# A change to a kernel

A Trainium2 kernel in Tile. Each change is traced through the code before it is run; then its result is given, and at the end why.

## The inputs

From the reference program:

~~~python
kernel_name = 'mk_prb_d1_jaxref_r4_ac90a2'
_drawn_inputs = setup_inputs
def setup_inputs(seed: int=0):
    np.random.seed(seed)
    _w = jnp.asarray
    def _L0_attn_setup():
        import jax, jax.numpy as jnp
        import numpy as np
        EMBED_DIM = 256
        NUM_HEADS = 16
        HEAD_DIM = EMBED_DIM // NUM_HEADS
        B, T = (2, 512)
        key = jax.random.key(seed)
        ks = jax.random.split(key, 7)
        s = 0.02
        return {'x': jax.random.normal(ks[0], (B, T, EMBED_DIM), dtype=jnp.float32), 'Wq': jax.random.normal(ks[1], (EMBED_DIM, EMBED_DIM), dtype=jnp.float32) * s, 'bq': jax.random.normal(ks[2], (EMBED_DIM,), dtype=jnp.float32) * s, 'Wkv': jax.random.normal(ks[3], (2 * HEAD_DIM, EMBED_DIM), dtype=jnp.float32) * s, 'bkv': jax.random.normal(ks[4], (2 * HEAD_DIM,), dtype=jnp.float32) * s, 'Wo': jax.random.normal(ks[5], (EMBED_DIM, EMBED_DIM), dtype=jnp.float32) * s, 'bo': jax.random.normal(ks[6], (EMBED_DIM,), dtype=jnp.float32) * s}
    _L0_attn_in = _L0_attn_setup()
    def _L0_ffn_setup():
        import jax, jax.numpy as jnp
        import numpy as np
        from jax import lax
        TOP_K = 1
        key = jax.random.key(seed)
        ks = jax.random.split(key, 9)
        B, N, C = (4, 512, 256)
        E, L, R = (6, 100, 16)
        return {'feats': jax.random.normal(ks[0], (B, N, C), jnp.float32), 'A': jax.random.normal(ks[1], (E, L, R), jnp.float32) * 0.05, 'B': jax.random.normal(ks[2], (E, R, C), jnp.float32) * 0.05, 'w_gate': jax.random.normal(ks[3], (C, E), jnp.float32) * 0.02, 'wt_w': jax.random.normal(ks[4], (C, C), jnp.float32) * (1.0 / np.sqrt(C)), 'wt_b': jax.random.normal(ks[5], (C,), jnp.float32) * 0.01, 'wd_w': jax.random.normal(ks[6], (C, C), jnp.float32) * (1.0 / np.sqrt(C)), 'wd_b': jax.random.normal(ks[7], (C,), jnp.float32) * 0.01, 'scale': jnp.full((1,), 0.001, jnp.float32)}
    _L0_ffn_in = _L0_ffn_setup()
    _d = {'L0_attn_x': _L0_attn_in['x'], 'L0_attn_Wq': _L0_attn_in['Wq'], 'L0_attn_bq': _L0_attn_in['bq'], 'L0_attn_Wkv': _L0_attn_in['Wkv'], 'L0_attn_bkv': _L0_attn_in['bkv'], 'L0_attn_Wo': _L0_attn_in['Wo'], 'L0_attn_bo': _L0_attn_in['bo'], 'L0_ffn_A': _L0_ffn_in['A'], 'L0_ffn_B': _L0_ffn_in['B'], 'L0_ffn_w_gate': _L0_ffn_in['w_gate'], 'L0_ffn_wt_w': _L0_ffn_in['wt_w'], 'L0_ffn_wt_b': _L0_ffn_in['wt_b'], 'L0_ffn_wd_w': _L0_ffn_in['wd_w'], 'L0_ffn_wd_b': _L0_ffn_in['wd_b'], 'L0_ffn_scale': _L0_ffn_in['scale']}
    _x0 = _d['L0_attn_x']
    _d['L0_attn_x'] = jax.random.normal(jax.random.fold_in(jax.random.key(seed), 1), (16, 512, 256), dtype=_x0.dtype)
    del _x0
    return _d
def setup_inputs(seed=0):
    import zlib
    import numpy as np
    out = dict(_drawn_inputs(seed))
    spreads = {}
    factors = {'L0_attn_Wq': 8.0,
     'L0_attn_bq': 8.0,
     'L0_attn_Wkv': 8.0,
     'L0_attn_bkv': 8.0,
     'L0_attn_Wo': 8.0,
     'L0_attn_bo': 5.436,
     'L0_ffn_A': 8.0,
     'L0_ffn_B': 8.0,
     'L0_ffn_w_gate': 8.0,
     'L0_ffn_wt_w': 8.0,
     'L0_ffn_wt_b': 8.0,
     'L0_ffn_wd_w': 8.0,
     'L0_ffn_wd_b': 8.0}
    for name, (base, spread) in spreads.items():
        noise = np.random.default_rng([zlib.crc32(name.encode()), seed]).standard_normal(out[name].shape)
        drawn = base * np.exp(spread * noise) if base else spread * noise
        out[name] = jnp.asarray(drawn.astype(out[name].dtype))
    for name, factor in factors.items():
        out[name] = (out[name] * factor).astype(out[name].dtype)
    return out
~~~

## The kernel

This version passes the check below.

~~~python
from contextlib import ExitStack
import concourse.bass as bass
import concourse.tile as tile
from concourse import bass_isa, mybir
from concourse.masks import make_identity
from concourse._compat import with_exitstack
F32 = mybir.dt.float32
FR = mybir.dt.float32r
BF = mybir.dt.bfloat16
AF = mybir.ActivationFunctionType
ALU = mybir.AluOpType
AX = mybir.AxisListType
PSUM = bass.MemoryType.PSUM
DRAM = bass.MemoryType.DRAM
NEG = -3.0e38
EXP_ZERO = -87.33654475
LOG_EPS = -15.942385152878742
@with_exitstack
def tile_kernel(ctx, tc, x, Wq, bq, Wkv, bkv, Wo, bo, A, B, w_gate, wt_w, wt_b, wd_w, wd_b, scale, out):
    nc = tc.nc
    ctx.enter_context(tc.manual_schedule())
    NB, T, C = x.shape
    E, L, R = A.shape
    H, D = 16, 16
    ER = E * R
    KR = 7 * D
    KS = KR + 3
    NU = ER + 2
    NM = C + 2
    NE = C + E + 2 * D
    HT = T // 2
    SL = 32
    nc.scalar.preload_act_table_set("natural_log_exp_and_others")
    const = ctx.enter_context(tc.tile_pool(name="const", bufs=1))
    dram = ctx.enter_context(tc.tile_pool(name="dram", bufs=3, space=DRAM))
    sb1 = ctx.enter_context(tc.tile_pool(name="sb1", bufs=1))
    sb2 = ctx.enter_context(tc.tile_pool(name="sb2", bufs=2))
    sb3 = ctx.enter_context(tc.tile_pool(name="sb3", bufs=3))
    ps_s = ctx.enter_context(tc.tile_pool(name="ps_s", bufs=2, space=PSUM))
    ps_o = ctx.enter_context(tc.tile_pool(name="ps_o", bufs=1, space=PSUM))
    ps_m = ctx.enter_context(tc.tile_pool(name="ps_m", bufs=3, space=PSUM))
    def bank(name):
        return ps_m.tile([128, 512], F32, tag="m", name=name)
    def mm3(ps, a, b, first=True, last=True):
        (a1, a2), (b1, b2) = a, b
        nc.tensor.matmul(ps, a1, b1, start=first, stop=False)
        nc.tensor.matmul(ps, a1, b2, start=False, stop=False)
        nc.tensor.matmul(ps, a2, b1, start=False, stop=last)
    def split(eng, p1, p2, src):
        eng.tensor_scalar(p1, src, 1.0, 0.0, ALU.mult, ALU.add)
        eng.tensor_tensor(p2, src, p1.bitcast(F32), ALU.subtract)
    def split3(parts, src, tmp):
        g = nc.gpsimd
        g.tensor_scalar(parts[:, 0], src, 1.0, 0.0, ALU.mult, ALU.add)
        g.tensor_tensor(tmp, src, parts[:, 0], ALU.subtract)
        g.tensor_scalar(parts[:, 1], tmp, 1.0, 0.0, ALU.mult, ALU.add)
        g.tensor_tensor(parts[:, 2], tmp, parts[:, 1], ALU.subtract)
    def at(pair, *idx):
        return (pair[0][idx], pair[1][idx])
    ALL = slice(None)
    def cols(t, n=128):
        return slice(t * n, t * n + n)
    scr = [sb3.tile([128, 2, 2, C], F32, tag="P", bufs=4, name=f"scr{i}") for i in range(4)]
    def load(shape, src, name, t=None):
        if t is None:
            t = const.tile(shape, F32, name=name)
        nc.sync.dma_start(t, src)
        return t
    xts = {}
    def load_x(b):
        xts[b] = sb2.tile([128, 4, C], F32, tag="xt", name=f"xt{b}")
        nc.sync.dma_start(xts[b], x[b].rearrange("(q p) c -> p q c", p=128))
    load_x(0)
    wq_s = load(None, Wq.rearrange("(j p) c -> p j c", p=128), None, scr[0][:, 0])
    bq_s = load([128, 2], bq.rearrange("(j p) -> p j", p=128), "bq_s")
    wd_s = load(None, wd_w.rearrange("(j p) c -> p j c", p=128), None, scr[0][:, 1])
    sc_s = load([128, 1], scale.unsqueeze(0).to_broadcast([128, 1]), "sc_s")
    wkv_s = load([2 * D, C], Wkv, "wkv_s")
    e1f = scr[3].rearrange("p a b c -> p (a b c)")[:, 0 : 2 * NE].rearrange("p (k e) -> p k e", k=2)
    nc.sync.dma_start(e1f[:, :, C : C + E], w_gate.rearrange("(k p) e -> p k e", p=128))
    kvb_s = load([128, 1, 2 * D], bkv.unsqueeze(0).unsqueeze(0).to_broadcast([128, 1, 2 * D]), "kvb_s")
    b_s = load([ER, C], B.rearrange("e r c -> (e r) c"), "b_s")
    a_s = load([L, E, R], A.rearrange("e l r -> l e r"), "a_s")
    wt_s = load(None, wt_w.rearrange("(j p) c -> p j c", p=128), None, scr[1][:, 0])
    yT = const.tile([128, 2, NU], F32, name="yT")
    mrow = const.tile([1, NM], F32, name="mrow")
    nc.sync.dma_start(mrow[:, 0:C], wd_b.unsqueeze(0))
    wo_s = load(None, Wo.rearrange("(j p) c -> p j c", p=128), None, scr[1][:, 1])
    bo_s = load([1, C], bo.unsqueeze(0), "bo_s")
    ident = const.tile([128, 128], F32, name="ident")
    make_identity(nc, ident)
    ident_b = const.tile([128, 128], BF, name="ident_b")
    nc.vector.tensor_copy(ident_b, ident)
    def fr_pair(shape, name):
        return (const.tile(shape, FR, name=name + "1"), const.tile(shape, FR, name=name + "2"))
    def tsplit(pair, src):
        nc.scalar.copy(pair[0], src)
        nc.vector.tensor_tensor(pair[1], src, pair[0].bitcast(F32), ALU.subtract)
    wq = fr_pair([128, 2, C], "wq")
    bqs = const.tile([128, 2], F32, name="bqs")
    desc = const.tile([128, 1, E], F32, name="desc")
    mlo = const.tile([128, 1], F32, name="mlo")
    mhi = const.tile([128, 1], F32, name="mhi")
    zw = fr_pair([128, 2, ER], "zw")
    bT = const.tile([128, 2, ER], F32, name="bT")
    e1w = fr_pair([128, 2, NE], "e1w")
    wo = fr_pair([128, 2, C], "wo")
    aT = fr_pair([ER, L], "aT")
    gw = fr_pair([L, NU], "gw")
    mw = fr_pair([NU, NM], "mw")
    bo3 = const.tile([3, C], BF, name="bo3")
    one3 = const.tile([3, 128], BF, name="one3")
    NK = 3
    kst = [const.tile([128, T + HT], BF, name=f"kst{i}") for i in range(NK)]
    vts = [const.tile([128, 4, 3 * D], F32, name=f"vt{i}") for i in range(NK)]
    def prep_q():
        for ck in range(2):
            p = bank(f"pwq{ck}")
            for j in range(2):
                nc.tensor.transpose(p[:, cols(j)], wq_s[:, j, cols(ck)], ident)
            tsplit(at(wq, ALL, ck), p[:, 0:C])
        nc.vector.tensor_scalar(bqs, bq_s, 0.25, None, ALU.mult)
    def prep_e():
        for ck in range(2):
            p = bank(f"pwd{ck}")
            for j in range(2):
                nc.tensor.transpose(p[:, cols(j)], wd_s[:, j, cols(ck)], ident)
            nc.tensor.transpose(p[:, C : C + 2 * D], wkv_s[:, cols(ck)], ident[: 2 * D, : 2 * D])
            nc.vector.tensor_scalar(e1f[:, ck, 0:C], p[:, 0:C], sc_s, None, ALU.mult)
            nc.scalar.copy(e1f[:, ck, C + E : NE], p[:, C : C + 2 * D])
        split(nc.vector, e1w[0], e1w[1], e1f)
    def prep_kv():
        for i in range(NK):
            nc.gpsimd.memset(kst[i][96:128], 1.0)
            nc.gpsimd.memset(vts[i], 1.0)
        for e in range(E):
            nc.gpsimd.memset(desc[:, :, e : e + 1], float(E - e))
        iv = ident.rearrange("p (j e d) -> p e j d", e=2, d=16)
        nc.vector.tensor_reduce(mlo, iv[:, 0], AX.XY, ALU.add)
        nc.vector.tensor_reduce(mhi, iv[:, 1], AX.XY, ALU.add)
    def prep_z():
        p = bank("pzw")
        for ck in range(2):
            nc.tensor.transpose(p[:, ck * ER : ck * ER + ER], b_s[:, cols(ck)], ident[:ER, :ER])
        for ck in range(2):
            tsplit(at(zw, ALL, ck), p[:, ck * ER : ck * ER + ER])
        nc.scalar.copy(bT.rearrange("p k e -> p (k e)"), p[:, 0 : 2 * ER])
        p = bank("paT")
        av = a_s.rearrange("l e r -> l (e r)")
        nc.tensor.transpose(p[:ER, :L], av, ident[:L, :L])
        tsplit(aT, p[:ER, :L])
        gf = const.tile([L, NU], F32, name="gf")
        nc.vector.tensor_copy(gf[:, 0:ER], av)
        nc.vector.memset(gf[:, ER:NU], 1.0)
        nc.vector.memset(gf[0:1, 0 : ER + 1], 0.0)
        split(nc.vector, gw[0], gw[1], gf)
    def prep_m():
        wtT = scr[2][:, 1]
        for ck in range(2):
            p = bank(f"pwt{ck}")
            for j in range(2):
                nc.tensor.transpose(p[:, cols(j)], wt_s[:, j, cols(ck)], ident)
            nc.scalar.copy(wtT[:, ck], p[:, 0:C])
        nc.vector.memset(yT, 0.0)
        nc.sync.dma_start(yT[:, :, ER : ER + 1], wt_b.rearrange("(j p o) -> p j o", p=128, o=1))
        for dk in range(2):
            p = bank(f"pyT{dk}")
            for ck in range(2):
                nc.tensor.matmul(p[:, 0:ER], wtT[:, ck, cols(dk)], bT[:, ck], start=ck == 0, stop=ck == 1)
            nc.scalar.copy(yT[:, dk, 0:ER], p[:, 0:ER])
        selr = const.tile([1, NU], F32, name="selr")
        nc.vector.memset(selr, 0.0)
        nc.vector.memset(selr[:, ER + 1 : NU], 1.0)
        nc.vector.tensor_scalar(mrow[:, 0:C], mrow[:, 0:C], sc_s[0:1], None, ALU.mult)
        nc.vector.memset(mrow[:, C:NM], 1.0)
        p = bank("pmw")
        for dk in range(2):
            nc.tensor.matmul(p[:NU, 0:C], yT[:, dk], e1f[:, dk, 0:C], start=dk == 0, stop=False)
        nc.tensor.matmul(p[:NU, 0:C], selr, mrow[:, 0:C], start=False, stop=True)
        p2 = bank("pmw2")
        nc.tensor.matmul(p2[:NU, 0:2], selr, mrow[:, C:NM], start=True, stop=True)
        mwf = scr[3].rearrange("p a b c -> p (a b c)")[:NU, 2 * NE : 2 * NE + NM]
        nc.scalar.copy(mwf[:, 0:C], p[:NU, 0:C])
        nc.scalar.copy(mwf[:, C:NM], p2[:NU, 0:2])
        split(nc.vector, mw[0], mw[1], mwf)
    def prep_o():
        wop = scr[2][:, 0].rearrange("p a (b c) -> p a b c", b=2)
        for j in range(2):
            for eo in range(2):
                nc.vector.tensor_copy(
                    wop[:, j].rearrange("p t (j e d) -> p t j e d", e=2, d=16)[:, :, :, eo, :],
                    wo_s[:, j].rearrange("p (t e j d) -> p t e j d", t=2, e=2, d=16)[:, :, eo],
                )
        for t in range(2):
            p = bank(f"pwo{t}")
            for j in range(2):
                nc.tensor.transpose(p[:, cols(j)], wop[:, j, t], ident)
            tsplit(at(wo, ALL, t), p[:, 0:C])
        bop = const.tile([1, 3, C], BF, name="bop")
        split3(bop, bo_s, bo_s)
        nc.sync.dma_start(bo3, bop)
        nc.vector.memset(one3, 1.0)
    class Batch:
        def __init__(self, b):
            self.b = b
            self.qst = {}
            self.M = {}
            self.ps = {}
            self.P_ = {}
            self.os = {}
            self.O = {}
        def tile(self, pool, shape, dt, tag, **kw):
            return pool.tile(shape, dt, tag=tag, name=f"{tag}_{self.b}", **kw)
        def stats(self, half):
            if half == 0:
                self.xt = xts.pop(self.b)
                self.st = self.tile(sb2, [128, 4, 6], F32, "st")
                self.mv = self.tile(sb2, [128, 4, 2], F32, "mv")
            for t in (2 * half, 2 * half + 1):
                nc.vector.bn_stats(self.st[:, t], self.xt[:, t])
                nc.vector.bn_aggr(self.mv[:, t], self.st[:, t])
            if half == 1:
                self.ve = self.tile(sb2, [128, 4], F32, "ve")
                nc.vector.tensor_scalar(self.ve, self.mv[:, :, 1], 1e-5, None, ALU.add)
        def lnexp(self):
            self.r0 = self.tile(sb2, [128, 4], F32, "r0")
            nc.scalar.activation(self.r0, self.ve, AF.Ln)
            nc.scalar.activation(self.r0, self.r0, AF.Exp, scale=-0.5)
        def norm(self):
            v = nc.vector
            nt = self.tile(sb2, [128, 4], F32, "nt")
            v.tensor_tensor(nt, self.r0, self.r0, ALU.mult)
            v.tensor_tensor(nt, nt, self.ve, ALU.mult)
            v.tensor_scalar(nt, nt, -0.5, 1.5, ALU.mult, ALU.add)
            rs = self.tile(sb2, [128, 4], F32, "rs")
            v.tensor_tensor(rs, self.r0, nt, ALU.mult)
            self.nm = self.tile(sb2, [128, 4], F32, "nmr")
            v.scalar_tensor_tensor(self.nm, self.mv[:, :, 0], -1.0, rs, ALU.mult, ALU.mult)
            self.r1 = self.tile(sb2, [128, 4], F32, "r1")
            v.tensor_scalar(self.r1, rs, 1.0, None, ALU.add)
            self.xn = self.tile(sb1, [128, 4, C], F32, "xn")
            for t in range(4):
                v.tensor_scalar(self.xn[:, t], self.xt[:, t], self.mv[:, t, 0:1], rs[:, t : t + 1], ALU.subtract, ALU.mult)
        def resid(self):
            self.w = self.tile(sb3, [128, 4, C], F32, "w", bufs=4)
            for t in range(4):
                nc.gpsimd.tensor_scalar(
                    self.w[:, t], self.xt[:, t], self.r1[:, t : t + 1], self.nm[:, t : t + 1], ALU.mult, ALU.add
                )
        def trans(self, ck):
            if ck == 0:
                self.X = (self.tile(sb1, [128, 2, T], FR, "X1"), self.tile(sb1, [128, 2, T], FR, "X2"))
            self.p = bank(f"pt{self.b}_{ck}")
            for t in range(4):
                nc.tensor.transpose(self.p[:, cols(t)], self.xn[:, t, cols(ck)], ident)
        def trans_ev(self, ck):
            nc.scalar.copy(self.X[0][:, ck], self.p)
            nc.vector.tensor_tensor(self.X[1][:, ck], self.p, self.X[0][:, ck].bitcast(F32), ALU.subtract)
        def q(self, j):
            if j == 0:
                self.qs = self.tile(sb1, [128, 2, 3, T], BF, "qs")
                self.dq = self.tile(dram, [3, D, H, T], BF, "dq")
            self.p = bank(f"pq{self.b}_{j}")
            for ck in range(2):
                mm3(self.p, at(wq, ALL, ck, cols(j)), at(self.X, ALL, ck), ck == 0, ck == 1)
        def q_ev(self, j):
            self.qf = self.tile(sb2, [128, T], F32, "qf")
            nc.scalar.activation(self.qf, self.p, AF.Identity, bias=bqs[:, j : j + 1], scale=0.25)
            split3(self.qs[:, j], self.qf, self.qf)
        def q_out(self, j):
            for a in range(3):
                nc.sync.dma_start(self.dq[a, :, 8 * j : 8 * j + 8].rearrange("d h t -> h d t"), self.qs[:, j, a])
        def q_in(self, f):
            qst = sb3.tile([128, H, HT], BF, tag="qst", name=f"qst{self.b}_{f}")
            self.qst[f] = qst
            src = self.dq[:, :, :, cols(f, HT)]
            nc.sync.dma_start(
                qst[0:96], src.rearrange("a d h t -> (a d h) t").unsqueeze(0).to_broadcast([2, 3 * D * H, HT])
            )
            nc.sync.dma_start(qst[96:112], src[0])
        def e(self, t):
            if t == 0:
                self.e1 = self.tile(sb2, [128, 4, NE], F32, "e1")
            self.p = bank(f"pe{self.b}_{t}")
            for ck in range(2):
                mm3(self.p[:, 0:NE], at(self.X, ALL, ck, cols(t)), at(e1w, ALL, ck), ck == 0, ck == 1)
        def e_ev(self, t):
            nc.scalar.copy(self.e1[:, t], self.p[:, 0:NE])
        def kv(self):
            v = nc.vector
            self.vt = vts[self.b % NK]
            kc = C + E
            v.tensor_tensor(
                self.vt[:, :, D : 2 * D], self.e1[:, :, kc + D : NE], kvb_s[:, :, D:].to_broadcast([128, 4, D]), ALU.add
            )
            kk = self.tile(sb2, [128, 6, D], F32, "kk")
            v.tensor_tensor(kk[:, 0:4], self.e1[:, :, kc : kc + D], kvb_s[:, :, 0:D].to_broadcast([128, 4, D]), ALU.add)
            v.tensor_tensor(kk[:, 4:6], kk[:, 0:2], kk[:, 2:4], ALU.subtract)
            self.kp = kp = self.tile(sb2, [128, 6, 7, D], BF, "kp")
            bc = [128, 6, 3, D]
            v.tensor_copy(kp[:, :, 0:3], kk.unsqueeze(2).to_broadcast(bc))
            v.tensor_tensor(kk, kk, kp[:, :, 0], ALU.subtract)
            v.tensor_copy(kp[:, :, 3:6], kk.unsqueeze(2).to_broadcast(bc))
            v.tensor_tensor(kp[:, :, 6], kk, kp[:, :, 3], ALU.subtract)
        def gate(self):
            v = nc.vector
            lg = self.e1[:, :, C : C + E]
            mx = self.tile(sb2, [128, 4, 1], F32, "mx")
            v.tensor_reduce(mx, lg, AX.X, ALU.max)
            oh = self.tile(sb2, [128, 4, E], F32, "oh")
            v.tensor_tensor(oh, lg, mx.to_broadcast([128, 4, E]), ALU.is_ge)
            v.tensor_tensor(oh, oh, desc.to_broadcast([128, 4, E]), ALU.mult)
            v.tensor_reduce(mx, oh, AX.X, ALU.max)
            self.oh = self.tile(sb2, [128, 4, E + 1, R], BF, "ohb")
            nc.gpsimd.memset(self.oh[:, :, E], 1.0)
            bc = [128, 4, E, R]
            v.tensor_tensor(
                self.oh[:, :, 0:E], oh.unsqueeze(3).to_broadcast(bc), mx.unsqueeze(3).to_broadcast(bc), ALU.is_equal
            )
        def ks(self, i):
            self.kst = kst[self.b % NK]
            c0, n = ((0, 4), (4, 2))[i]
            self.p = bank(f"pk{self.b}_{i}")
            for t in range(n):
                nc.tensor.matmul(
                    self.p[:KR, cols(t)], self.kp[:, c0 + t].rearrange("p a d -> p (a d)"), ident_b, start=True, stop=True
                )
        def ks_ev(self, i):
            c0, n = ((0, 4), (4, 2))[i]
            nc.scalar.copy(self.kst[0:KR, c0 * 128 : (c0 + n) * 128], self.p[:KR, 0 : n * 128])
        def mask(self):
            self.p = bank(f"pm{self.b}")
            for t in range(4):
                nc.tensor.matmul(
                    self.p[:112, cols(t)], self.oh[:, t].rearrange("p e r -> p (e r)"), ident_b, start=True, stop=True
                )
        def mask_ev(self):
            self.mk = self.tile(sb2, [112, T], F32, "mk")
            nc.scalar.copy(self.mk, self.p[:112])
        def z(self):
            self.p = bank(f"pz{self.b}")
            for ck in range(2):
                mm3(self.p[:ER], at(zw, ALL, ck), at(self.X, ALL, ck), ck == 0, ck == 1)
        def pair(self, n, name):
            return (
                self.tile(sb1, [n, T], FR, "F1"),
                self.tile(sb1, [n, T], FR, "F2"),
            )
        def z_ev(self):
            zm = self.tile(sb1, [ER, T], F32, "zu")
            nc.vector.tensor_tensor(zm, self.p[:ER], self.mk[:ER], ALU.mult)
            self.Z = self.pair(ER, "Z")
            split(nc.gpsimd, self.Z[0], self.Z[1], zm)
        def s(self):
            self.p = bank(f"pS{self.b}")
            mm3(self.p[:L], aT, self.Z)
        def s_ev(self):
            self.fs = self.tile(sb1, [L, T], F32, "fs")
            nc.scalar.copy(self.fs, self.p[:L])
        def s_max(self):
            fm = self.tile(sb1, [L, T], F32, "fm")
            nc.gpsimd.partition_all_reduce(fm, self.fs, L, bass_isa.ReduceOp.max)
            nc.gpsimd.tensor_tensor(self.fs, self.fs, fm, ALU.subtract)
        def s_exp(self):
            nc.scalar.activation(self.fs, self.fs, AF.Exp, scale=0.0625)
        def p_split(self):
            self.P = self.pair(L, "P")
            split(nc.gpsimd, self.P[0], self.P[1], self.fs)
        def g(self):
            self.p = bank(f"pG{self.b}")
            mm3(self.p[:NU], gw, self.P)
        def g_ev(self):
            u = self.tile(sb1, [NU, T], F32, "zu")
            nc.vector.tensor_tensor(u, self.p[:NU], self.mk[:NU], ALU.mult)
            self.U = self.pair(NU, "U")
            split(nc.gpsimd, self.U[0], self.U[1], u)
        def m(self, t):
            if t == 0:
                self.dl = self.tile(sb1, [128, 4, C], F32, "dl")
                self.rd = self.tile(sb2, [128, 4], F32, "rd")
            self.p = bank(f"pM{self.b}_{t}")
            mm3(self.p[:, 0:NM], at(self.U, ALL, cols(t)), mw)
        def m_ev(self, t):
            nc.vector.reciprocal(self.rd[:, t : t + 1], self.p[:, C : C + 1])
            nc.vector.scalar_tensor_tensor(
                self.dl[:, t], self.p[:, 0:C], self.rd[:, t : t + 1], self.e1[:, t, 0:C], ALU.mult, ALU.add
            )
        def fin(self):
            g1 = self.tile(sb1, [128, 4, C], F32, "g1")
            nc.vector.tensor_scalar(g1, self.dl, EXP_ZERO, LOG_EPS - EXP_ZERO, ALU.is_lt, ALU.mult)
            nc.vector.scalar_tensor_tensor(self.w, self.dl, EXP_ZERO, self.w, ALU.max, ALU.add)
            nc.gpsimd.tensor_tensor(self.w, self.w, g1, ALU.add)
        def amax(self, n):
            g, h = n // H, n % H
            if h == 0:
                self.M[g] = self.tile(sb2, [128, H], F32, "M")
            p = bank(f"pA{self.b}_{n}")
            nc.tensor.matmul(p, self.qst[g // 2][0:KR, h, cols(g % 2)], self.kst[0:KR, HT:], start=True, stop=True)
            rl = self.tile(sb3, [128, HT], F32, "rl")
            nc.scalar.activation(rl, p[:, HT:], AF.Relu)
            jk = self.tile(sb3, [128, HT], BF, "jk")
            nc.vector.tensor_tensor_reduce(jk, p[:, 0:HT], rl, 1.0, NEG, ALU.add, ALU.max, accum_out=self.M[g][:, h : h + 1])
        def m_split(self, g):
            self.mp = self.tile(sb2, [128, 3, H], BF, "mp")
            M = self.M.pop(g)
            nc.gpsimd.tensor_scalar(M, M, -1.0, 0.0, ALU.mult, ALU.add)
            split3(self.mp, M, M)
        def m_trans(self, g):
            self.p = bank(f"pMt{self.b}_{g}")
            nc.tensor.matmul(self.p[: 3 * H, 0:128], self.mp.rearrange("p a h -> p (a h)"), ident_b, start=True, stop=True)
        def m_rows(self, g):
            mt = self.tile(sb2, [3 * H, 128], BF, "mt")
            nc.scalar.copy(mt, self.p[: 3 * H, 0:128])
            for a in range(3):
                nc.sync.dma_start(self.qst[g // 2][KR + a : KR + a + 1, :, cols(g % 2)], mt[a * H : a * H + H])
        def score(self, k):
            g, c, i = k // 8, k % 8 // 2, k % 2
            p = self.ps[k] = ps_s.tile([128, 2, T], F32, tag="s", name=f"ps{self.b}_{k}")
            for n in range(2):
                hp = 4 * (g % 2) + 2 * i + n
                nc.tensor.matmul(
                    p[:, n], self.kst[0:KS, cols(c)], self.qst[g // 2][0:KS, :, cols(hp, 32)], start=True, stop=True
                )
        def exp(self, k):
            P = self.P_[k] = sb3.tile([128, 2, T], F32, tag="P", bufs=4, name=f"P{self.b}_{k}")
            nc.scalar.activation(P, self.ps.pop(k), AF.Exp)
        def pv(self, u):
            g, c = u // 4, u % 4
            if c == 0:
                self.po = ps_o.tile([128, T], F32, tag="o", name=f"po{self.b}_{g}")
            lv = self.vt[:, c, D : 3 * D] if g % 2 == 0 else self.vt[:, c, 0 : 2 * D]
            for j in range(4):
                nc.tensor.matmul(self.po[32 * j : 32 * j + 32], lv, self.P_[2 * u + j // 2][:, j % 2], start=c == 0, stop=c == 3)
            del self.P_[2 * u], self.P_[2 * u + 1]
        def o_ev(self, g):
            o = self.os[g] = sb3.tile([128, T], F32, tag="os", name=f"os{self.b}_{g}")
            nc.vector.tensor_copy(o.rearrange("p (t h) -> p h t", h=H), self.po.rearrange("p (h t) -> p h t", h=H))
        def den(self, i):
            self.dr = self.tile(dram, [4, 2, T], F32, "dr")
            self.dc = self.tile(sb2, [128, 32], F32, "dc")
            nc.sync.dma_start(self.dc[0:64], self.os[2 * i][16:128:32])
            nc.sync.dma_start(self.dc[64:128], self.os[2 * i + 1][0:128:32])
        def num(self, i):
            self.a = self.tile(sb2, [128, T], F32, "ao")
            nc.gpsimd.tensor_scalar(self.a, self.os[2 * i + 1], mhi, 0.0, ALU.mult, ALU.add)
            nc.vector.scalar_tensor_tensor(self.a, self.os[2 * i], mlo, self.a, ALU.mult, ALU.add)
        def rec(self, i):
            nc.vector.reciprocal(self.dc, self.dc)
        def den_out(self, i):
            nc.sync.dma_start(self.dr[:, 0], self.dc[0:64])
            nc.sync.dma_start(self.dr[:, 1], self.dc[64:128])
        def den_in(self, i):
            self.rb = self.tile(sb2, [128, T], F32, "rb")
            nc.sync.dma_start(self.rb, self.dr.rearrange("j e t -> (j e) t").unsqueeze(1).to_broadcast([8, 16, T]))
        def quot(self, i):
            nc.gpsimd.tensor_tensor(self.a, self.a, self.rb, ALU.mult)
        def o_split(self, i):
            self.O[i] = (self.tile(sb1, [128, T], FR, f"O1{i}"), self.tile(sb1, [128, T], FR, f"O2{i}"))
            split(nc.gpsimd, self.O[i][0], self.O[i][1], self.a)
        def wo(self, t2):
            if t2 == 0:
                self.y = self.tile(sb1, [128, 4, C], F32, "y")
            self.p = bank(f"py{self.b}_{t2}")
            for k in range(2):
                pk = self.p[:, cols(k, C)]
                for i in range(2):
                    mm3(pk, at(self.O[i], ALL, cols(2 * t2 + k)), at(wo, ALL, i), i == 0, False)
                nc.tensor.matmul(pk, one3, bo3, start=False, stop=True)
        def wo_ev(self, t2):
            two = slice(2 * t2, 2 * t2 + 2)
            nc.vector.tensor_tensor(
                self.y[:, two].rearrange("p a c -> p (a c)"), self.p, self.w[:, two].rearrange("p a c -> p (a c)"), ALU.add
            )
        def store(self):
            nc.sync.dma_start(out[self.b].rearrange("(q p) c -> p q c", p=128), self.y)
    plan = {}
    def put(slot, name, *args):
        plan.setdefault(slot, []).append((name, args))
    put(-68, "stats", 0)
    put(-67, "stats", 1)
    put(-66, "lnexp")
    put(-65, "norm")
    put(-64, "resid")
    for ck in range(2):
        put(-60 + ck, "trans", ck)
        put(-59 + ck, "trans_ev", ck)
    for j in range(2):
        put(-57 + 2 * j, "q", j)
        put(-56 + 2 * j, "q_ev", j)
        put(-53 + 2 * j, "q_out", j)
        put(-26 + 16 * j, "q_in", j)
    for t, sl in enumerate((-53, -51, -47, -46)):
        put(sl, "e", t)
        put(sl + 1, "e_ev", t)
    put(-44, "kv")
    put(-43, "gate")
    put(-41, "ks", 0)
    put(-40, "ks_ev", 0)
    put(-40, "ks", 1)
    put(-39, "ks_ev", 1)
    put(-39, "mask")
    put(-38, "mask_ev")
    put(-37, "z")
    put(-36, "z_ev")
    put(-33, "s")
    put(-32, "s_ev")
    put(-31, "s_max")
    put(-27, "s_exp")
    put(-26, "p_split")
    put(-23, "g")
    put(-22, "g_ev")
    for t in range(4):
        put(-13 + t, "m", t)
        put(-12 + t, "m_ev", t)
    put(-7, "fin")
    LEAD = 15
    for n in range(64):
        put(n // 2 - LEAD, "amax", n)
    for g in range(4):
        put(8 * g + 8 - LEAD, "m_split", g)
        put(8 * g + 9 - LEAD, "m_trans", g)
        put(8 * g + 10 - LEAD, "m_rows", g)
    for g in range(4):
        put(8 * g + 8, "o_ev", g)
    for i in range(2):
        s0 = 16 * i + 17
        put(s0, "den", i)
        put(s0 + 1, "num", i)
        put(s0 + 2, "rec", i)
        put(s0 + 3, "den_out", i)
        put(s0 + 5, "den_in", i)
        put(s0 + 7, "quot", i)
        put(s0 + 8, "o_split", i)
    for t2 in range(2):
        put(46 + 2 * t2, "wo", t2)
        put(47 + 2 * t2, "wo_ev", t2)
    put(50, "store")
    first, last = min(plan), max(plan)
    once = {-68: [prep_q], -61: [prep_e], -54: [prep_kv], -45: [prep_z], -38: [prep_o], -36: [prep_m]}
    bs = {}
    for s in range(first, SL * (NB - 1) + last + 1):
        for f in once.get(s, []):
            f()
        if s % SL == 0 and 3 <= s // SL + 3 < NB:
            pass
        b, k = s // SL, s % SL
        if 0 <= s + 1 < SL * NB:
            bs[(s + 1) // SL].score((s + 1) % SL)
        if 0 <= s < SL * NB:
            bs[b].exp(k)
        if s % 2 == 0 and 0 < s <= SL * NB:
            bs[(s - 1) // SL].pv((s - 2) % SL // 2)
        for b in range(NB):
            r = s - SL * b
            if r == first and b not in bs:
                bs[b] = Batch(b)
            if b > 0 and r == first - 4:
                load_x(b)
            for name, args in plan.get(r, []):
                getattr(bs[b], name)(*args)
_INS = [
    "L0_attn_x", "L0_attn_Wq", "L0_attn_bq", "L0_attn_Wkv", "L0_attn_bkv", "L0_attn_Wo", "L0_attn_bo",
    "L0_ffn_A", "L0_ffn_B", "L0_ffn_w_gate", "L0_ffn_wt_w", "L0_ffn_wt_b", "L0_ffn_wd_w", "L0_ffn_wd_b", "L0_ffn_scale",
]
def kernel(**inputs):
    import numpy as _np
    import concourse.bacc as _bacc
    from concourse.bass_utils import run_bass_kernel_spmd as _run
    nc = _bacc.Bacc("TRN2", target_bir_lowering=False, num_devices=1)
    arrays, args = {}, []
    for name in _INS:
        a = _np.ascontiguousarray(inputs[name])
        arrays[f"in_{name}"] = a
        args.append(nc.dram_tensor(f"in_{name}", a.shape, mybir.dt.from_np(a.dtype), kind="ExternalInput").ap())
    shape = inputs["L0_attn_x"].shape
    args.append(nc.dram_tensor("out_0", shape, F32, kind="ExternalOutput").ap())
    with tile.TileContext(nc) as tc:
        tile_kernel(tc, *args)
    r = _run(nc, [arrays], core_ids=[0])
    return r.results[0]["out_0"]
~~~

## The check

Each version is built for the chip and then run in the instruction-level simulator with its race detector on. The run must end, and the outputs must be finite and agree with the reference within bounds. A version can fail by a data race, a semaphore race, a deadlock, NaN or inf, wrong values, a read of memory that it has not written, or a refusal by the build. The simulator fills memory that was never written with NaN and refuses most reads of bytes that still belong to an earlier tile. Tile gives a tile its slot at its first write; tiles of one tag take their slots in the order in which the code first writes them, while other ready work may be reordered; a deadlock over slots is found when the kernel is built.

## Change 1, to the kernel above

~~~diff
--- before.py
+++ after.py
@@ -36,9 +36,9 @@
     sb1 = ctx.enter_context(tc.tile_pool(name="sb1", bufs=1))
     sb2 = ctx.enter_context(tc.tile_pool(name="sb2", bufs=2))
     sb3 = ctx.enter_context(tc.tile_pool(name="sb3", bufs=3))
-    ps_s = ctx.enter_context(tc.tile_pool(name="ps_s", bufs=2, space=PSUM))
+    ps_s = ctx.enter_context(tc.tile_pool(name="ps_s", bufs=3, space=PSUM))
     ps_o = ctx.enter_context(tc.tile_pool(name="ps_o", bufs=1, space=PSUM))
-    ps_m = ctx.enter_context(tc.tile_pool(name="ps_m", bufs=3, space=PSUM))
+    ps_m = ctx.enter_context(tc.tile_pool(name="ps_m", bufs=1, space=PSUM))
     def bank(name):
         return ps_m.tile([128, 512], F32, tag="m", name=name)
     def mm3(ps, a, b, first=True, last=True):
@@ -177,10 +177,10 @@
         for dk in range(2):
             nc.tensor.matmul(p[:NU, 0:C], yT[:, dk], e1f[:, dk, 0:C], start=dk == 0, stop=False)
         nc.tensor.matmul(p[:NU, 0:C], selr, mrow[:, 0:C], start=False, stop=True)
+        mwf = scr[3].rearrange("p a b c -> p (a b c)")[:NU, 2 * NE : 2 * NE + NM]
+        nc.scalar.copy(mwf[:, 0:C], p[:NU, 0:C])
         p2 = bank("pmw2")
         nc.tensor.matmul(p2[:NU, 0:2], selr, mrow[:, C:NM], start=True, stop=True)
-        mwf = scr[3].rearrange("p a b c -> p (a b c)")[:NU, 2 * NE : 2 * NE + NM]
-        nc.scalar.copy(mwf[:, 0:C], p[:NU, 0:C])
         nc.scalar.copy(mwf[:, C:NM], p2[:NU, 0:2])
         split(nc.vector, mw[0], mw[1], mwf)
     def prep_o():
@@ -204,7 +204,7 @@
         def __init__(self, b):
             self.b = b
             self.qst = {}
-            self.M = {}
+            self.pA = {}
             self.ps = {}
             self.P_ = {}
             self.os = {}
@@ -242,7 +242,7 @@
             for t in range(4):
                 v.tensor_scalar(self.xn[:, t], self.xt[:, t], self.mv[:, t, 0:1], rs[:, t : t + 1], ALU.subtract, ALU.mult)
         def resid(self):
-            self.w = self.tile(sb3, [128, 4, C], F32, "w", bufs=4)
+            self.w = self.tile(sb3, [128, 4, C], F32, "w", bufs=3)
             for t in range(4):
                 nc.gpsimd.tensor_scalar(
                     self.w[:, t], self.xt[:, t], self.r1[:, t : t + 1], self.nm[:, t : t + 1], ALU.mult, ALU.add
@@ -266,6 +266,7 @@
         def q_ev(self, j):
             self.qf = self.tile(sb2, [128, T], F32, "qf")
             nc.scalar.activation(self.qf, self.p, AF.Identity, bias=bqs[:, j : j + 1], scale=0.25)
+        def q_split(self, j):
             split3(self.qs[:, j], self.qf, self.qf)
         def q_out(self, j):
             for a in range(3):
@@ -285,7 +286,7 @@
             for ck in range(2):
                 mm3(self.p[:, 0:NE], at(self.X, ALL, ck, cols(t)), at(e1w, ALL, ck), ck == 0, ck == 1)
         def e_ev(self, t):
-            nc.scalar.copy(self.e1[:, t], self.p[:, 0:NE])
+            nc.vector.tensor_copy(self.e1[:, t], self.p[:, 0:NE])
         def kv(self):
             v = nc.vector
             self.vt = vts[self.b % NK]
@@ -327,7 +328,7 @@
                 )
         def ks_ev(self, i):
             c0, n = ((0, 4), (4, 2))[i]
-            nc.scalar.copy(self.kst[0:KR, c0 * 128 : (c0 + n) * 128], self.p[:KR, 0 : n * 128])
+            nc.vector.tensor_copy(self.kst[0:KR, c0 * 128 : (c0 + n) * 128], self.p[:KR, 0 : n * 128])
         def mask(self):
             self.p = bank(f"pm{self.b}")
             for t in range(4):
@@ -336,7 +337,7 @@
                 )
         def mask_ev(self):
             self.mk = self.tile(sb2, [112, T], F32, "mk")
-            nc.scalar.copy(self.mk, self.p[:112])
+            nc.vector.tensor_copy(self.mk, self.p[:112])
         def z(self):
             self.p = bank(f"pz{self.b}")
             for ck in range(2):
@@ -347,10 +348,11 @@
                 self.tile(sb1, [n, T], FR, "F2"),
             )
         def z_ev(self):
-            zm = self.tile(sb1, [ER, T], F32, "zu")
-            nc.vector.tensor_tensor(zm, self.p[:ER], self.mk[:ER], ALU.mult)
+            self.zm = self.tile(sb1, [ER, T], F32, "zu")
+            nc.vector.tensor_tensor(self.zm, self.p[:ER], self.mk[:ER], ALU.mult)
+        def z_split(self):
             self.Z = self.pair(ER, "Z")
-            split(nc.gpsimd, self.Z[0], self.Z[1], zm)
+            split(nc.gpsimd, self.Z[0], self.Z[1], self.zm)
         def s(self):
             self.p = bank(f"pS{self.b}")
             mm3(self.p[:L], aT, self.Z)
@@ -370,45 +372,60 @@
             self.p = bank(f"pG{self.b}")
             mm3(self.p[:NU], gw, self.P)
         def g_ev(self):
-            u = self.tile(sb1, [NU, T], F32, "zu")
-            nc.vector.tensor_tensor(u, self.p[:NU], self.mk[:NU], ALU.mult)
+            self.u = self.tile(sb1, [NU, T], F32, "zu")
+            nc.vector.tensor_tensor(self.u, self.p[:NU], self.mk[:NU], ALU.mult)
+        def u_split(self):
             self.U = self.pair(NU, "U")
-            split(nc.gpsimd, self.U[0], self.U[1], u)
-        def m(self, t):
+            split(nc.gpsimd, self.U[0], self.U[1], self.u)
+        def d(self, t):
             if t == 0:
                 self.dl = self.tile(sb1, [128, 4, C], F32, "dl")
                 self.rd = self.tile(sb2, [128, 4], F32, "rd")
             self.p = bank(f"pM{self.b}_{t}")
             mm3(self.p[:, 0:NM], at(self.U, ALL, cols(t)), mw)
-        def m_ev(self, t):
+        def d_ev(self, t):
             nc.vector.reciprocal(self.rd[:, t : t + 1], self.p[:, C : C + 1])
             nc.vector.scalar_tensor_tensor(
                 self.dl[:, t], self.p[:, 0:C], self.rd[:, t : t + 1], self.e1[:, t, 0:C], ALU.mult, ALU.add
             )
         def fin(self):
-            g1 = self.tile(sb1, [128, 4, C], F32, "g1")
-            nc.vector.tensor_scalar(g1, self.dl, EXP_ZERO, LOG_EPS - EXP_ZERO, ALU.is_lt, ALU.mult)
+            self.g1 = self.tile(sb1, [128, 4, C], F32, "g1")
+            nc.vector.tensor_scalar(self.g1, self.dl, EXP_ZERO, LOG_EPS - EXP_ZERO, ALU.is_lt, ALU.mult)
             nc.vector.scalar_tensor_tensor(self.w, self.dl, EXP_ZERO, self.w, ALU.max, ALU.add)
-            nc.gpsimd.tensor_tensor(self.w, self.w, g1, ALU.add)
-        def amax(self, n):
-            g, h = n // H, n % H
-            if h == 0:
-                self.M[g] = self.tile(sb2, [128, H], F32, "M")
-            p = bank(f"pA{self.b}_{n}")
-            nc.tensor.matmul(p, self.qst[g // 2][0:KR, h, cols(g % 2)], self.kst[0:KR, HT:], start=True, stop=True)
-            rl = self.tile(sb3, [128, HT], F32, "rl")
-            nc.scalar.activation(rl, p[:, HT:], AF.Relu)
-            jk = self.tile(sb3, [128, HT], BF, "jk")
-            nc.vector.tensor_tensor_reduce(jk, p[:, 0:HT], rl, 1.0, NEG, ALU.add, ALU.max, accum_out=self.M[g][:, h : h + 1])
+        def fin2(self):
+            nc.gpsimd.tensor_tensor(self.w, self.w, self.g1, ALU.add)
+        def amax(self, k):
+            p = self.pA[k] = ps_s.tile([128, 2, T], F32, tag="s", name=f"pA{self.b}_{k}")
+            for n in range(2):
+                g, h = k // 8, (2 * k + n) % H
+                nc.tensor.matmul(
+                    p[:, n], self.qst[g // 2][0:KR, h, cols(g % 2)], self.kst[0:KR, HT:], start=True, stop=True
+                )
+        def amax_ev(self, k):
+            g = k // 8
+            if k % 8 == 0:
+                self.M = self.tile(sb2, [128, H], F32, "M")
+            p = self.pA.pop(k)
+            rl = self.tile(sb3, [128, 2, HT], F32, "rl")
+            nc.scalar.activation(rl, p[:, :, HT:], AF.Relu)
+            for n in range(2):
+                h = (2 * k + n) % H
+                jk = self.tile(sb3, [128, HT], BF, "jk")
+                nc.vector.tensor_tensor_reduce(
+                    jk, p[:, n, 0:HT], rl[:, n], 1.0, NEG, ALU.add, ALU.max, accum_out=self.M[:, h : h + 1]
+                )
         def m_split(self, g):
-            self.mp = self.tile(sb2, [128, 3, H], BF, "mp")
-            M = self.M.pop(g)
-            nc.gpsimd.tensor_scalar(M, M, -1.0, 0.0, ALU.mult, ALU.add)
-            split3(self.mp, M, M)
-        def m_trans(self, g):
+            v, M = nc.vector, self.M
+            self.mp = mp = self.tile(sb2, [128, 3, H], BF, "mp")
+            v.tensor_scalar(M, M, -1.0, None, ALU.mult)
+            v.tensor_copy(mp[:, 0], M)
+            v.tensor_tensor(M, M, mp[:, 0], ALU.subtract)
+            v.tensor_copy(mp[:, 1], M)
+            v.tensor_tensor(mp[:, 2], M, mp[:, 1], ALU.subtract)
+        def m(self, g):
             self.p = bank(f"pMt{self.b}_{g}")
             nc.tensor.matmul(self.p[: 3 * H, 0:128], self.mp.rearrange("p a h -> p (a h)"), ident_b, start=True, stop=True)
-        def m_rows(self, g):
+        def m_ev(self, g):
             mt = self.tile(sb2, [3 * H, 128], BF, "mt")
             nc.scalar.copy(mt, self.p[: 3 * H, 0:128])
             for a in range(3):
@@ -442,7 +459,7 @@
             nc.sync.dma_start(self.dc[64:128], self.os[2 * i + 1][0:128:32])
         def num(self, i):
             self.a = self.tile(sb2, [128, T], F32, "ao")
-            nc.gpsimd.tensor_scalar(self.a, self.os[2 * i + 1], mhi, 0.0, ALU.mult, ALU.add)
+            nc.vector.tensor_scalar(self.a, self.os[2 * i + 1], mhi, None, ALU.mult)
             nc.vector.scalar_tensor_tensor(self.a, self.os[2 * i], mlo, self.a, ALU.mult, ALU.add)
         def rec(self, i):
             nc.vector.reciprocal(self.dc, self.dc)
@@ -473,55 +490,47 @@
             )
         def store(self):
             nc.sync.dma_start(out[self.b].rearrange("(q p) c -> p q c", p=128), self.y)
-    plan = {}
+    plan, pieces = {}, {}
     def put(slot, name, *args):
         plan.setdefault(slot, []).append((name, args))
-    put(-68, "stats", 0)
-    put(-67, "stats", 1)
-    put(-66, "lnexp")
-    put(-65, "norm")
-    put(-64, "resid")
-    for ck in range(2):
-        put(-60 + ck, "trans", ck)
-        put(-59 + ck, "trans_ev", ck)
-    for j in range(2):
-        put(-57 + 2 * j, "q", j)
-        put(-56 + 2 * j, "q_ev", j)
-        put(-53 + 2 * j, "q_out", j)
-        put(-26 + 16 * j, "q_in", j)
-    for t, sl in enumerate((-53, -51, -47, -46)):
-        put(sl, "e", t)
-        put(sl + 1, "e_ev", t)
-    put(-44, "kv")
-    put(-43, "gate")
-    put(-41, "ks", 0)
-    put(-40, "ks_ev", 0)
-    put(-40, "ks", 1)
-    put(-39, "ks_ev", 1)
-    put(-39, "mask")
-    put(-38, "mask_ev")
-    put(-37, "z")
-    put(-36, "z_ev")
-    put(-33, "s")
-    put(-32, "s_ev")
-    put(-31, "s_max")
-    put(-27, "s_exp")
-    put(-26, "p_split")
-    put(-23, "g")
-    put(-22, "g_ev")
-    for t in range(4):
-        put(-13 + t, "m", t)
-        put(-12 + t, "m_ev", t)
-    put(-7, "fin")
-    LEAD = 15
-    for n in range(64):
-        put(n // 2 - LEAD, "amax", n)
+    def piece(slot, name, *args):
+        pieces.setdefault(slot, []).append((name, args))
+        put(slot + 1, name + "_ev", *args)
+    LEAD = 16
     for g in range(4):
         put(8 * g + 8 - LEAD, "m_split", g)
-        put(8 * g + 9 - LEAD, "m_trans", g)
-        put(8 * g + 10 - LEAD, "m_rows", g)
-    for g in range(4):
-        put(8 * g + 8, "o_ev", g)
+        piece(8 * g + 9 - LEAD, "m", g)
+    put(-72, "stats", 0)
+    put(-71, "stats", 1)
+    put(-70, "lnexp")
+    put(-69, "norm")
+    for ck, sl in enumerate((-67, -66)):
+        piece(sl, "trans", ck)
+    for j, sl in enumerate((-64, -61)):
+        piece(sl, "q", j)
+        put(sl + 2, "q_split", j)
+        put(sl + 6, "q_out", j)
+        put(-26 + 16 * j, "q_in", j)
+    for t, sl in enumerate((-59, -57, -54, -52)):
+        piece(sl, "e", t)
+    put(-50, "kv")
+    put(-49, "gate")
+    piece(-48, "ks", 0)
+    piece(-46, "ks", 1)
+    piece(-45, "mask")
+    piece(-42, "z")
+    put(-40, "z_split")
+    piece(-36, "s")
+    put(-34, "s_max")
+    put(-30, "s_exp")
+    put(-29, "p_split")
+    piece(-24, "g")
+    put(-22, "u_split")
+    put(-21, "resid")
+    for t, sl in enumerate((-18, -17, -12, -11)):
+        piece(sl, "d", t)
+    put(-9, "fin")
+    put(-7, "fin2")
     for i in range(2):
         s0 = 16 * i + 17
         put(s0, "den", i)
@@ -529,27 +538,16 @@
         put(s0 + 2, "rec", i)
         put(s0 + 3, "den_out", i)
         put(s0 + 5, "den_in", i)
-        put(s0 + 7, "quot", i)
-        put(s0 + 8, "o_split", i)
-    for t2 in range(2):
-        put(46 + 2 * t2, "wo", t2)
-        put(47 + 2 * t2, "wo_ev", t2)
-    put(50, "store")
+    for i, s0 in enumerate((27, 40)):
+        put(s0, "quot", i)
+        put(s0 + 1, "o_split", i)
+    for t2, sl in enumerate((45, 56)):
+        piece(sl, "wo", t2)
+    put(58, "store")
     first, last = min(plan), max(plan)
-    once = {-68: [prep_q], -61: [prep_e], -54: [prep_kv], -45: [prep_z], -38: [prep_o], -36: [prep_m]}
+    once = {-72: [prep_q], -65: [prep_e], -58: [prep_kv], -50: [prep_z], -44: [prep_o], -40: [prep_m]}
     bs = {}
     for s in range(first, SL * (NB - 1) + last + 1):
-        for f in once.get(s, []):
-            f()
-        if s % SL == 0 and 3 <= s // SL + 3 < NB:
-            pass
-        b, k = s // SL, s % SL
-        if 0 <= s + 1 < SL * NB:
-            bs[(s + 1) // SL].score((s + 1) % SL)
-        if 0 <= s < SL * NB:
-            bs[b].exp(k)
-        if s % 2 == 0 and 0 < s <= SL * NB:
-            bs[(s - 1) // SL].pv((s - 2) % SL // 2)
         for b in range(NB):
             r = s - SL * b
             if r == first and b not in bs:
@@ -557,6 +555,31 @@
             if b > 0 and r == first - 4:
                 load_x(b)
             for name, args in plan.get(r, []):
+                if name.endswith("_ev"):
+                    getattr(bs[b], name)(*args)
+        for f in once.get(s, []):
+            f()
+        k = s - 1 + LEAD
+        if 0 <= k < SL * NB:
+            bs[k // SL].amax_ev(k % SL)
+        if 0 <= s < SL * NB:
+            bs[s // SL].exp(s % SL)
+        for b in range(NB):
+            r = s - SL * b
+            for name, args in plan.get(r, []):
+                if not name.endswith("_ev"):
+                    getattr(bs[b], name)(*args)
+        if 0 <= s + 1 < SL * NB:
+            bs[(s + 1) // SL].score((s + 1) % SL)
+        if s % 2 == 0 and 0 < s <= SL * NB:
+            bs[(s - 1) // SL].pv((s - 2) % SL // 2)
+            if s % 8 == 0:
+                bs[(s - 1) // SL].o_ev((s - 8) % SL // 8)
+        k = s + LEAD
+        if 0 <= k < SL * NB:
+            bs[k // SL].amax(k % SL)
+        for b in range(NB):
+            for name, args in pieces.get(s - SL * b, []):
                 getattr(bs[b], name)(*args)
 _INS = [
     "L0_attn_x", "L0_attn_Wq", "L0_attn_bq", "L0_attn_Wkv", "L0_attn_bkv", "L0_attn_Wo", "L0_attn_bo",
~~~

### Trace

**Step 1. Hunks in order.**
- Pools: `ps_s` bufs 2→3, `ps_m` bufs 3→1.
- `prep_m`: the copy of `p` to `mwf` moves ahead of `bank("pmw2")`.
- `Batch`: dict `M` becomes dict `pA`; tag "w" bufs 4→3.
- `q_split`, `z_split` and `u_split` are cut off from their evacuations, `fin2` from `fin`; `zm`, `u`, `g1` become attributes.
- `e_ev`, `ks_ev`, `mask_ev` move to VectorE.
- Old `m`/`m_ev` become `d`/`d_ev`; old `m_trans`/`m_rows` become `m`/`m_ev`.
- `amax` handles two heads in a two-bank "s" tile; new `amax_ev`; `rl` becomes [128, 2, HT].
- `m_split` and the first operation of `num` move to VectorE.
- The plan is renumbered, with `piece` and a rewritten main loop; `o_ev` is called from the loop.

**Step 2. PSUM space.** An "s" tile is 2 × 512 × 4 = 4096 bytes, two banks. Three make 6, `ps_o` has 1 and `ps_m` 1: 8 of 8 banks. It fits exactly.

**Step 3. Can two pieces hold the one `ps_m` bank together?** A piece is emitted last in slot s and its `_ev` first in slot s+1, so two pieces in one slot would be fatal. Batches are 32 apart, so residues mod 32 matter.
- m (-7, 1, 9, 17): 25, 1, 9, 17.
- trans: 29, 30. q: 0, 3. e: 5, 7, 10, 12.
- ks: 16, 18. mask: 19. z: 22. s: 28. g: 8.
- d: 14, 15, 20, 21. wo (45, 56): 13, 24.

All 24 differ. Each bank is therefore evacuated, in emission order, before the next first write, and `self.p` is not overwritten early.

**Step 4. Setup functions on that bank.** They run after the `_ev` phase and before pieces. `prep_e` at -65 follows `trans_ev(1)` at -65; `prep_z` at -50 follows `e_ev(3)` at -51; `prep_o` at -44 follows `mask_ev` at -44; `prep_m` at -40 follows `z_ev` at -41. Batch 1's first piece comes at -35. Inside them, `prep_q`, `prep_e`, `prep_o` and `prep_z` evacuate each bank before the next `bank` call. In `prep_m`, `nc.scalar.copy(mwf[:, 0:C], p[:NU, 0:C])` now precedes `bank("pmw2")`, which closes the one place where two were open.

**Step 5. The "s" tag rotation.** Slot s emits `amax_ev(s+15)`, `exp(s)`, then `score(s+1)`, then `amax(s+16)`. The tile order is A(s+14), S(s), A(s+15), S(s+1), A(s+16). S(s+1) can take the place of A(s+14), read by `amax_ev` in slot s-1. A(s+16) can take the place of S(s), read by `exp(s)` earlier in the same slot. First trips: s=-16 emits amax(0), s=-15 its ev, s=-1 score(0), s=0 exp(0). Last: k stops at 32·NB in every guard. No later reader is waited for.

**Step 6. `amax` values.** For k=0 the heads are 0, 1; for k=7, 14, 15; for k=8, g=1 and heads 0, 1. `kst[0:KR, HT:]` is 768-256 = 512 columns, one bank per n. `p[:, n, 0:HT]` plus Relu of the second half is the old formula. `rl` is written by ScalarE before VectorE reads it. VectorE has only one PSUM input there, which the Trainium skill's PSUM page requires. ScalarE's Relu and the VectorE read of the same bank are ordered by `rl`.

**Step 7. Is `self.M` replaced too soon?** Group g ends with `amax_ev(8g+7)` at slot 8g-8. `m_split(g)` is in slot 8g-8, in the later non-`_ev` phase. The next `M` is taken at 8g-7. Then piece `m` at 8g-7 and `m_ev` at 8g-6, so rows 112..114 of `qst` are written at -6, 2, 10, 18, before score(8g) at 8g-1 = -1, 7, 15, 23. All 16 columns of `M` have been written.

**Step 8. `qst`, `dq`, `qs`.** `q_split` at -62 and -59 uses the `qf` of evs at -63 and -60. `q_out` comes at -58 and -55, `q_in` at -26 and -10, amax(0) at -16 and amax(16) at 0. The three `qst` buffers: the next batch's second fill at 22 takes over the first half, last read by score(15) at 14. `dq` is read until -10. `qs` is last read at -55 and rewritten from -30.

**Step 9. Does the late `resid` outlive its inputs?** `resid` moved from -64 to -21. `xt` has 2 buffers: load of b+2 occurs at 64-76 = -12, after -21. `r1` and `nmr`, written at -69, are rewritten by b+2 at -5. Tag "w" with 3: written -21, last read by `wo_ev(1)` at 57, reused by b+3 at 75. `fin` at -9 follows `resid`. All clear.

**Step 10. Single-buffer SBUF tags.**
- `xn`: -69 to -66, next -37. `X1`/`X2`: -66 to z at -42, next -34.
- `F1`/`F2`: Z -40 to -36, P -29 to -24, U -22 to -11, next Z -8. `zu`: -41/-40, -23/-22, next -9.
- `fs`: -35 to -29, next -3. `dl`: -17 to -9; `g1`: -9 to -7.
- `O`: first half 28 to 56, next 60; second 41 to 56. `y`: 46 to 58, next 78.

Two-buffer ones: `e1` -58 to -10, reuse at 6; `mk` -44 to -23, reuse at 20. `vts`: last `pv` at 32, b+3 writes at 46. `kst`: last score at 30, b+3 writes at 49.

**Step 11. P tiles, `po` and the quotient.** `exp(s)` precedes `pv` in a slot; it takes the buffer of exp(s-4), consumed by `pv` by s-2 for even s and by s-1 for odd s. `scr` is last used at -40, before exp(0). `o_ev` at s=8 gives g=0 and at s=32 g=3, after the closing `pv` and before the next at s+2. `os` from 8 is reused at 32, last read at 18; that from 24 is reused at 48, read until 34. `self.a`: num 18, quot 27, split 28, next num 34; then 40 and 41. `rb` arrives at 22 and 38.

**Step 12. Names, operands and ends.** Every `name + "_ev"` exists: trans, q, e, ks, mask, z, s, g, d, m, wo. `self.M`, `self.u`, `self.zm` and `self.g1` shadow no method. Moved evacuations are PSUM to SBUF on VectorE, and no GpSimd operation gains a PSUM operand. The `m_split` arithmetic is the same three-part split. `max(plan)` is `store` at 58. SBUF: "w" falls by 4 KiB and `rl` grows by 3 KiB.

**Step 13. Forecast.** No fault was found. Every wait and buffer handover points to earlier-emitted work, so neither a cycle nor a stale read is expected. The riskiest access is the next first write of the single `ps_m` bank; the distinct residues, together with the loop `if name.endswith("_ev")` ahead of the setup functions and the pieces, close it. The forecast is a pass.

Verdict before the run: it passes the check (chance of passing: 93 in 100).

### Result

The version passed the check.

## Why change 1 passed

A near version deadlocked:

~~~text
DeadlockException: Deadlock detected!
Tile pwd0_198 (needed by I-199, InstMatmult from kernel.py::127) is waiting for a slot of tag 'm' of pool 'ps_m' (bufs=1); all of that tag's slots are held by pt0_1_193.
If the tiles on a line above must be live at the same time, raise bufs= for their tag or give some of them another tag.
  line 600, in kernel: with tile.TileContext(nc) as tc:
~~~

From that version to this one:

~~~diff
--- before.py
+++ after.py
@@ -178,8 +178,8 @@
             nc.tensor.matmul(p[:NU, 0:C], yT[:, dk], e1f[:, dk, 0:C], start=dk == 0, stop=False)
         nc.tensor.matmul(p[:NU, 0:C], selr, mrow[:, 0:C], start=False, stop=True)
+        mwf = scr[3].rearrange("p a b c -> p (a b c)")[:NU, 2 * NE : 2 * NE + NM]
+        nc.scalar.copy(mwf[:, 0:C], p[:NU, 0:C])
         p2 = bank("pmw2")
         nc.tensor.matmul(p2[:NU, 0:2], selr, mrow[:, C:NM], start=True, stop=True)
-        mwf = scr[3].rearrange("p a b c -> p (a b c)")[:NU, 2 * NE : 2 * NE + NM]
-        nc.scalar.copy(mwf[:, 0:C], p[:NU, 0:C])
         nc.scalar.copy(mwf[:, C:NM], p2[:NU, 0:2])
         split(nc.vector, mw[0], mw[1], mwf)
@@ -549,6 +549,4 @@
     bs = {}
     for s in range(first, SL * (NB - 1) + last + 1):
-        for f in once.get(s, []):
-            f()
         for b in range(NB):
             r = s - SL * b
@@ -560,4 +558,6 @@
                 if name.endswith("_ev"):
                     getattr(bs[b], name)(*args)
+        for f in once.get(s, []):
+            f()
         k = s - 1 + LEAD
         if 0 <= k < SL * NB:
~~~

The change cuts `ps_m` to `bufs=1`, so every piece, setup transpose and `pMt` product shares one "m" slot. Tile gives that slot in code order, and `tc.manual_schedule()` fixes each engine's order, so a new bank whose write and copies are emitted before the old bank's evacuation on the same engine waits on a release that can only come later.

Slot -65 is the first tight place; slot -44, with `mask_ev` and `prep_o`, is the same kind. Piece `trans(1)` fills `pt0_1` at the end of slot -66, and its reader `trans_ev(1)` is planned for -65, where `prep_e` also runs. This version runs the `name.endswith("_ev")` loop first and `for f in once.get(s, []):` after it, so the bank is free when `prep_e` asks for `pwd0`.

The near version ran `once` first. Its message names exactly that pair: `pwd0_198` is waiting while `pt0_1_193` holds all slots.

The `prep_m` lines guard the same tag: copying `p` to `mwf` before `bank("pmw2")` keeps two banks from being open together. The message stops at `prep_e`, so whether the old order there would deadlock was not run by itself. Between pieces, the 24 slots modulo 32 are all different, so each `_ev` at slot+1 precedes the next piece. The rule comes from the stated slot order and the message.

On a chip. No chip run of this version is shown, and a pass in the simulator leaves that open.

The trace in hindsight. The forecast was right. Steps 3 and 4 decided it: 24 distinct residues, and "`prep_e` at -65 follows `trans_ev(1)` at -65", the very order whose reverse deadlocked; Step 4 also closed `pmw2`. Step 11 is loose, though not false, in "by s-1 for odd s": `pv` at even slot t consumes exp(t-2) and exp(t-1), so for odd s the buffer of exp(s-4) is consumed at s-3. That is earlier, and its conclusion stands. The other slot numbers recount correctly. The pass settles for the checker the doubts over the "s" rotation, the late `resid` and the three "w" buffers.

To carry over. When a pool tag shared by pipelined pieces and one-time setup is cut to one buffer, check in every slot that the evacuation of the open tile is emitted before the next tile's first write, setup functions included, and that no function opens a second tile before evacuating the first.
